# A change to a kernel

A Trainium2 kernel in raw Bass. Each change is traced through the code before it is run; then its result is given, and at the end why.

## The inputs

The reference program's inputs, by name, type and shape:

~~~text
L0_attn_inputs: float32 [8, 512, 256]
L0_attn_W_qkv: float32 [256, 4096]
L0_attn_W_out: float32 [2048, 256]
L0_ffn_alpha: float32 []
L0_ffn_w_gate: float32 [256, 8]
L0_ffn_b_gate: float32 [8]
L0_ffn_W1m: float32 [256, 1024]
L0_ffn_b1m: float32 [1024]
L0_ffn_W2m: float32 [1024, 256]
L0_ffn_b2m: float32 [256]
L0_ffn_W1e: float32 [8, 256, 1024]
L0_ffn_b1e: float32 [8, 1024]
L0_ffn_W2e: float32 [8, 1024, 256]
L0_ffn_b2e: float32 [8, 256]
L1_attn_W_write: float32 [256, 256]
L1_attn_W_read: float32 [256, 256]
L1_attn_decay: float32 [4]
L1_attn_log_alpha: float32 [4]
L1_ffn_g1: float32 [256]
L1_ffn_g2: float32 [256]
L1_ffn_wq: float32 [256, 256]
L1_ffn_wk: float32 [256, 64]
L1_ffn_wv: float32 [256, 64]
L1_ffn_wo: float32 [256, 256]
L1_ffn_gate: float32 [256, 4]
L1_ffn_w1: float32 [4, 256, 768]
L1_ffn_w2: float32 [4, 768, 256]
L1_ffn_w3: float32 [4, 256, 768]
~~~

## The kernel

This version passes the check below. Parts that the changes do not touch are left out, as marked.

~~~python
import numpy as np
import concourse.bass as bass
from concourse import mybir
from contextlib import ExitStack
F32 = mybir.dt.float32
F32R = mybir.dt.float32r
ALU = mybir.AluOpType
ACT = mybir.ActivationFunctionType
AX = mybir.AxisListType
SEQ = 512
D = 256
NP = 16
class Line:
    def __init__(self, counts):
        self.ops = []
        self.passed = {}
        self.counts = counts
        self.last = None
    def wait(self, *tokens):
        for tok in tokens:
            if tok is None:
                continue
            sem, val = tok
            if self.passed.get(sem.name, 0) < val:
                self.passed[sem.name] = val
                self.ops.append(lambda e, s=sem, v=val: e.wait_ge(s, v))
    def do(self, fn, sem=None, wait=(), by=1):
        self.wait(*wait)
        if sem is None:
            self.ops.append(fn)
            return None
        self.counts[sem.name] = self.counts.get(sem.name, 0) + by
        self.ops.append(lambda e: fn(e).then_inc(sem, by))
        self.last = (sem, self.counts[sem.name])
        return self.last
# ... lines 36 to 38 left out
def phase1(nc, NB, x_d, wqkv_d, wout_d, rel_d, id_d, wg_d, bg_d, al_d, xh_d, xl_d, s0_d, idx_d, cw_d):
    NG = NB * NP
    counts = {}
    with ExitStack() as ctx:
        def sb(name, shape, dt=F32):
            return ctx.enter_context(nc.sbuf_tensor("a_" + name, shape, dt))
        def sem(name):
            return nc.alloc_semaphore(name="a_" + name)
# ... lines 47 to 62 left out
        X = sb("X", [128, 4, D])
# ... lines 64 to 73 left out
        WG = sb("WG", [128, 2, 8])
# ... lines 75 to 82 left out
        s_out = sem("out")
        s_const = sem("const")
        s_wh, s_wl = sem("wh"), sem("wl")
        s_bn, s_rs, s_xn = sem("bn"), sem("rs"), sem("xn")
        s_xt, s_xhi, s_xlo = sem("xt"), sem("xhi"), sem("xlo")
# ... lines 88 to 92 left out
        s_t, s_pta, s_ptv = sem("t"), sem("pta"), sem("ptv")
        s_pv, s_oh, s_ol = sem("pv"), sem("oh"), sem("ol")
        s_xm, s_g, s_ga, s_gi, s_gs = sem("xm"), sem("g"), sem("ga"), [sem(f"gi{i}") for i in range(3)], sem("gs")
        s_g2 = sem("g2")
        s_f, s_so = sem("f"), [sem("so0"), sem("so1")]
        SP, PE, DVE, AC, PO = (Line(counts) for _ in range(5))
        T = {}
# ... lines 100 to 118 left out
        chunks = [("q", 0), ("k", 0), ("v", 0), ("o", 0), ("q", 1), ("o", 1), ("k", 1), ("v", 1),
                  ("q", 2), ("o", 2), ("q", 3), ("o", 3), ("k", 2), ("v", 2), ("q", 4), ("o", 4),
                  ("q", 5), ("o", 5), ("k", 3), ("v", 3), ("q", 6), ("o", 6), ("q", 7), ("o", 7)]
        stage = [SO[:, 0:2, :], SO[:, 2:4, :]] + [PT[:, i, :].rearrange("p (a b) -> p a b", a=2) for i in range(4)]
        def w_slot(n):
            return n if n < 4 else n % 2
        def load_w(n):
            kind, j = chunks[n]
            sl = w_slot(n)
            prev = [m for m in range(n) if w_slot(m) == sl]
            free = [T["wl", chunks[prev[-1]]]] if prev else []
            free += [T["wh", chunks[prev[-1]]]] if prev else []
            T["w", n] = SP.do(lambda e: e.dma_start(stage[sl], w_src(kind, j)), s_in[2 + sl], free, by=16)
# ... lines 132 to 135 left out
            T["wh", ch] = PO.do(lambda e: e.tensor_scalar(hi, stage[sl], 1.0, 1.0, ALU.mult, ALU.mult),
                                s_wh, [T["w", n]])
# ... lines 138 to 141 left out
            T["wl", ch] = DVE.do(lambda e: e.tensor_tensor(lo, stage[sl], hi.bitcast(F32), ALU.subtract),
                                 s_wl, [T["w", n], T["wh", ch]])
# ... lines 144 to 190 left out
        def three(out, stat, mov, kts, sem_, waits, first=True, last=True):
# ... lines 192 to 263 left out
        TUNITS = [[(0, 0)], [(0, 1), (0, 3)], [(0, 2), (1, 2)], [(1, 0)], [(1, 1), (1, 3)]]
# ... lines 265 to 423 left out
            def dv(fn, *w):
                return DVE.do(fn, s_ga, w)
# ... lines 426 to 461 left out
        late = []
# ... lines 463 to 539 left out
def phase2(nc, NB, xh_d, xl_d, idx_d, cw_d, al_d, w1m_d, b1m_d, w2m_d, b2m_d, w1e_d, b1e_d, w2e_d, b2e_d, x_d, s0_d,
           x1_d, xn_d, rs_d):
    NT = NB * 24
    LEAD = 2
    counts = {}
    with ExitStack() as ctx:
        def sb(name, shape, dt=F32):
            return ctx.enter_context(nc.sbuf_tensor("b_" + name, shape, dt))
        def sem(name):
            return nc.alloc_semaphore(name="b_" + name)
# ... lines 550 to 559 left out
        S1 = sb("S1", [128, 2, 1024])
# ... lines 561 to 567 left out
        YO = sb("YO", [128, 2, 4, D])
# ... lines 569 to 579 left out
        AL = sb("AL", [128, 2])
        IX = sb("IX", [1, NB * 8], mybir.dt.uint32)
        ps = [ctx.enter_context(nc.psum_tensor(f"b_ps{i}", [128, 512], F32)) for i in range(7)]
# ... lines 583 to 587 left out
        s_cw, s_al, s_ix, s_xn = sem("cw"), sem("al"), sem("ix"), sem("xn")
# ... lines 589 to 591 left out
        s_o2, s_th, s_x1, s_bn, s_rs, s_sq, s_r2, s_hf, s_o3 = (sem(n) for n in (
            "o2", "th", "res", "bn", "rs", "sq", "r2", "hf", "o3"))
        s_wh, s_wl, s_a, s_bb = sem("wh"), sem("wl"), sem("a"), sem("bb")
        s_m1, s_ge, s_hh, s_hl, s_m2, s_yo = sem("m1"), sem("ge"), sem("hh"), sem("hl"), sem("m2"), sem("yo")
        SP, PE, DVE, AC, PO = (Line(counts) for _ in range(5))
        T = {}
# ... lines 598 to 605 left out
        def expert(e, b, k):
            if (b, k) not in picked:
                picked[b, k] = e.value_load(IX[0:1, 8 * b + k:8 * b + k + 1], min_val=0, max_val=7)
            return picked[b, k]
        picked = {}
        def load_w(w):
            b, k = order[w]
            w1 = [T.get(("stage1",)), T["ix"]]
            w2 = [T.get(("stage2",)), T["ix"]]
            if k == 0:
                T["w1", w] = SP.do(lambda e: e.dma_start(S1[:, :, :], w1m_d.rearrange("(t p) n -> p t n", p=128)),
                                   s_w[0], w1, by=16)
                T["w2", w] = SP.do(lambda e: e.dma_start(S2[:, :, :], w2m_d.rearrange("(t p) n -> p t n", p=128)),
                                   s_w[1], w2, by=16)
                T["b1", w] = SP.do(lambda e: e.dma_start(B1[:, 4, :], b1m_d), s_b1[4], by=16)
                T["b2", w] = SP.do(lambda e: e.dma_start(B2[:, 4, :], b2m_d.partition_broadcast(128)),
                                   s_b2[4], by=16)
                return
            sl = 2 * (b % 2) + k - 1
            T["w1", w] = SP.do(lambda e: e.dma_start(
                S1[:, :, :], w1e_d[bass.ds(expert(e, b, k - 1), 1), :, :].rearrange(
                    "a (t p) n -> p (a t) n", p=128)), s_w[0], w1, by=16)
            T["w2", w] = SP.do(lambda e: e.dma_start(
                S2[:, :, :], w2e_d[bass.ds(expert(e, b, k - 1), 1), :, :].rearrange(
                    "a (t p) n -> p (a t) n", p=128)), s_w[1], w2, by=16)
            T["b1", w] = SP.do(lambda e: e.dma_start(
                B1[:, sl, :], b1e_d[bass.ds(expert(e, b, k - 1), 1), :, :].rearrange("a p n -> p (a n)")),
                s_b1[sl], [T.get(("ge", (b - 2) * 24 + 8 * k + 7))], by=16)
            T["b2", w] = SP.do(lambda e: e.dma_start(
                B2[:, sl, :], b2e_d[bass.ds(expert(e, b, k - 1), 1), :].partition_broadcast(128)),
                s_b2[sl], [T.get(("bb", b - 2))], by=16)
# ... lines 637 to 648 left out
                T["wh", w, c] = PO.do(lambda e: e.tensor_scalar(h, st, 1.0, 1.0, ALU.mult, ALU.mult), s_wh,
                                      [T["w1", w], last1])
                T["wl", w, c] = DVE.do(lambda e: e.tensor_tensor(l, st, h.bitcast(F32), ALU.subtract), s_wl,
                                       [T["wh", w, c], last1])
# ... lines 653 to 658 left out
                T["wh", w, c] = PO.do(lambda e: e.tensor_scalar(h, st, f, 1.0, ALU.mult, ALU.mult), s_wh,
                                      [T["w2", w], ft, last2])
                T["wl", w, c] = DVE.do(lambda e: e.scalar_tensor_tensor(
                    out=l, in0=st, scalar=f, in1=h.bitcast(F32), op0=ALU.mult, op1=ALU.subtract), s_wl,
                    [T["wh", w, c], last2])
# ... lines 664 to 667 left out
        def mm1(n):
# ... lines 669 to 673 left out
            waits = [T["x", b], T["wh", v, j // 2], T["wl", v, j // 2], T.get(("ge", n - 3))]
            q = 0
            for kt in range(2):
                for a, m in ((h, Xh), (h, Xl), (l, Xh)):
                    tok = PE.do(lambda e, a=a, m=m, kt=kt, q=q: e.matmul(
                        pH[n % 3][:, :], a[:, kt, js], m[:, b % 2, kt, :], start=q == 0, stop=q == 5),
                        s_m1 if q == 5 else None, waits)
# ... lines 681 to 690 left out
            T["hh", n] = PO.do(lambda e: e.tensor_scalar(HH[:, n % 3, :], H[:, n % 3, :], 1.0, 1.0,
                                                         ALU.mult, ALU.mult), s_hh,
                               [T["ge", n], T.get(("m2", n - 3))])
            T["hl", n] = DVE.do(lambda e: e.tensor_tensor(HL[:, n % 3, :], H[:, n % 3, :],
                                                          HH[:, n % 3, :].bitcast(F32), ALU.subtract), s_hl,
                                [T["hh", n], T.get(("m2", n - 3))])
        def mm2(n):
# ... lines 698 to 701 left out
            waits = [T["hh", n], T["hl", n], T["wh", v, 4 + j // 2], T["wl", v, 4 + j // 2]]
            if n % 24 == 0:
                waits.append(T.get(("yo", b - 2)))
            for i in range(4):
                ts = slice(128 * i, 128 * i + 128)
                out = pY[b % 2][i // 2][:, 256 * (i % 2):256 * (i % 2) + 256]
                for q, (a, m) in enumerate(((HH, h), (HH, l), (HL, h))):
                    st = n % 24 == 0 and i % 2 == 0 and q == 0
                    sp = n % 24 == 23 and q == 2
                    tok = PE.do(lambda e, a=a, m=m, out=out, ts=ts, st=st, sp=sp: e.matmul(
                        out, a[:, n % 3, ts], m[:, j, :], start=st, stop=sp, skip_group_check=True),
                        s_m2 if i == 3 and q == 2 else None, waits)
# ... lines 714 to 826 left out
        for step in sorted(tail):
            tail[step](NB - 1)
        T["o3"] = SP.do(lambda e: e.dma_start(rs_d, R2[:, :, :]), s_o3, [T["r2", NB - 1]], by=16)
        SP.wait(*[T["y", b] for b in range(max(0, NB - 2), NB)], T["o2", NB - 1], T["o3"])
# ... lines 831 to 836 left out
GROUPS = ((0, 6), (6, 2))
def place(gr):
    per = [n * SEQ + 128 for _, n in GROUPS]
    tiles = [n * SEQ * 2 // 128 + 3 for _, n in GROUPS]
    return per[gr], 4 * sum(per[:gr]), tiles[gr], sum(tiles[:gr])
ROUTED = sum(4 * place(g)[0] for g in range(len(GROUPS)))
TILES = sum(place(g)[2] for g in range(len(GROUPS)))
# ... lines 844 to 856 left out
    gate=[(102, ())], route=[(108, ())])
# ... lines 858 to 860 left out
def phase3(nc, NB, xn_d, rs_d, cos_d, sin_d, msk_d, mkt_d, pos_d, id_d, tri_d, g1_d, g2_d, wq_d, wk_d, wv_d, wo_d, gate_d,
# ... lines 862 to 866 left out
    with ExitStack() as ctx:
        def sb(name, shape, dt=F32):
            return ctx.enter_context(nc.sbuf_tensor("c_" + name, shape, dt))
        def sem(name):
            return nc.alloc_semaphore(name="c_" + name)
# ... lines 872 to 874 left out
        PT = sb("PT", [128, NPT, SEQ])
        QA = sb("QA", [128, 4, 16, 64], F32R)
        KA = sb("KA", [128, 4, 6, 64], F32R)
# ... lines 878 to 888 left out
        AT = sb("AT", [128, 4, D])
# ... lines 890 to 929 left out
        WG = sb("WG", [128, 4, 2])
        RW = sb("RW", [128, 4, 2])
        RWI = sb("RWI", [128, 4, 2], mybir.dt.uint32)
# ... lines 933 to 941 left out
        ps = [ctx.enter_context(nc.psum_tensor(f"c_ps{i}", [128, 512], F32)) for i in range(8)]
# ... lines 943 to 945 left out
        (s_c, s_w, s_tab) = (sem(n) for n in ("c", "w", "tab"))
        s_xa, s_xd, s_xe = sem("xa"), sem("xd"), sem("xe")
        s_xt, s_xh, s_xl = sem("xt"), sem("xh"), sem("xl")
# ... lines 949 to 951 left out
        s_st, s_ex, s_mk, s_pv, s_os = (sem(n) for n in ("st", "ex", "mk", "pv", "os"))
# ... lines 953 to 955 left out
        s_xf, s_gl, s_g, s_ga, s_ps, s_sc, s_z = sem("xf"), sem("gl"), sem("g"), sem("ga"), sem("ps"), sem("sc"), sem("z")
        s_dv, s_v2, s_ds, s_ar, s_av, s_rh, s_rl, s_dr, s_s1 = (sem(n) for n in (
            "dv", "v2", "ds", "ar", "av", "rh", "rl", "dr", "s1"))
        s_o1, s_o2, s_o3, s_o4 = (sem(n) for n in ("o1", "o2", "o3", "o4"))
        SP, PE, DVE, AC, PO = (Line(counts) for _ in range(5))
        T = {}
        G = T.get
# ... lines 963 to 966 left out
        def load_tok(dst, src, b, sem_, *w):
            return SP.do(lambda e: e.dma_start(dst, src[rows(b), :].rearrange("(t p) d -> p t d", p=128)), sem_, w,
# ... lines 969 to 989 left out
        to = ld(15, st_o.rearrange("p (a b) -> p a b", a=2), wo_d.rearrange("(t p) n -> p t n", p=128))
# ... lines 991 to 998 left out
        def pool(fn, sem_=s_c, *w):
            return PO.do(fn, sem_, w)
# ... lines 1001 to 1015 left out
        for kt in range(2):
# ... lines 1017 to 1051 left out
                T["xl", b, kt] = DVE.do(lambda e: e.tensor_tensor(lo, pX[m][:, :], hi.bitcast(F32), ALU.subtract),
                                        s_xl, [T["xh", b, kt], T["z1"]] + old)
# ... lines 1054 to 1059 left out
        def three(out, stat, mov, kts, sem_, waits, start=True, stop=True):
            n = 0
            for kt in kts:
                sh, sl = stat(kt)
                mh, ml = mov(kt)
                for a, c in ((sh, mh), (sh, ml), (sl, mh)):
                    st, sp = start and n == 0, stop and n == 3 * len(kts) - 1
                    tok = PE.do(lambda e, a=a, c=c, st=st, sp=sp: e.matmul(
                        out, a, c, start=st, stop=sp, skip_group_check=True),
                        sem_ if n == 3 * len(kts) - 1 else None, waits if n == 0 else ())
# ... lines 1070 to 1074 left out
        def a2(b, i):
# ... lines 1076 to 1079 left out
            def after():
# ... lines 1081 to 1091 left out
                T["v", b, i] = AC.do(lambda e: e.activation(
                    VP[:, b % 3, i, :, 0:16], pX[m][:, 320:384].rearrange("p (h d) -> p h d", d=16), ACT.Copy,
                    scale=r), s_v, [t, T["vone"], G(("pv", 4 * (b - 3) + 3))])
# ... lines 1095 to 1113 left out
        def a3(b, kind, a):
            m = bank()
            for i in range(4):
                if kind == "q":
                    src = QA[:, i, 2 * a:2 * a + 2, :].rearrange("p h d -> p (h d)")
                else:
                    c = 3 * (a // 2) + a % 2
                    src = KA[:, i, c:c + 2, :].rearrange("p h d -> p (h d)")
# ... lines 1122 to 1136 left out
                T["kt", H, x, 1] = DVE.do(lambda e: e.tensor_copy(KT[64:128, H % 3, 1 - x, 1, :], pX[m][64:128, :]),
                                          s_kt, w)
                free[m] = [T["kt", H, x, 0], T["kt", H, x, 1]]
            return after
        def group(tile3, tile2, tile1, tile0):
            out = []
            for a in range(2):
                for h in range(2):
                    out += [[(a, h, tile3, 0)], [(a, h, tile2, 0), (a, h, tile0, 384)]]
            return out + [[(0, h, tile1, 0), (1, h, tile1, 256)] for h in range(2)]
        UNITS = group(3, 2, 1, 0)
        TUNITS = group(0, 1, 2, 3)
# ... lines 1149 to 1224 left out
        def c_pv(g, ks):
            b, j = divmod(g, 4)
            for k in ks:
                for q in range(4):
                    u, c = pt_at[q // 2, q % 2, k]
                    n = 10 * g + u
                    last = k == 3 and q == 3
# ... lines 1232 to 1241 left out
        def e1(b, j):
# ... lines 1243 to 1248 left out
            def after():
                src = pX[m][:, :].rearrange("p (i h d) -> p i h d", i=4, h=4)
                rc = DVE.do(lambda e: e.reciprocal(RC[:, :, :], src[:, :, :, 16:17].rearrange(
                    "p i h o -> p i (h o)")), s_rc, [tok, G("atl")])
                dst = AT[:, :, 64 * j:64 * j + 64].rearrange("p i (h d) -> p i h d", d=16)
# ... lines 1254 to 1349 left out
        def chain(steps):
            last = [G("gend")]
            def go(i):
                for k in range(i, min(i + 3, len(steps))):
                    st = steps[k]
# ... lines 1355 to 1364 left out
        def e_route(b):
# ... lines 1366 to 1375 left out
            last = b + 1 in ends
            def after():
# ... lines 1378 to 1383 left out
                steps = [
# ... lines 1385 to 1393 left out
                if last:
# ... lines 1395 to 1399 left out
                    if gr + 1 < len(GROUPS):
                        per, base, _, _ = place(gr + 1)
# ... lines 1402 to 1429 left out
        def d_v(b, half):
# ... lines 1431 to 1436 left out
            def after():
                dst = V2[:, 2 * half:2 * half + 2, :].rearrange("p a b -> p (a b)")
# ... lines 1439 to 1442 left out
        def d_scores(b, p, u):
            n = (b * 2 + p) * 5 + u
            m = bank()
            wait = xtoks(b) + free[m]
            for q, (h, k, c) in enumerate(LUNITS[u]):
# ... lines 1448 to 1451 left out
                tok = three(pX[m][:, c:c + w], lambda kt: (XTh[r, p, s], XTl[r, p, s]),
                            lambda kt: (XTh[r, p, t], XTl[r, p, t]), (0,),
                            s_ds, wait, start=q == 0)
                wait = [tok] if u == 2 else ()
# ... lines 1456 to 1465 left out
        def d_av(b, p, ks):
            for k in ks:
                for h in range(2):
                    u, c = l_at[h, k]
                    hh = 2 * p + h
                    last = k == 3 and h == 1
# ... lines 1472 to 1506 left out
        fns = dict(a1=a1, a2=a2, a3=a3, d_v=d_v, ds=d_scores, reads=d_reads, mt=m_trans, e1=e1, e2=e2, wo=e_wo,
                   gate=e_gate, route=e_route)
# ... lines 1509 to 1513 left out
        for slot, _, fn, a in sorted(want):
# ... lines 1515 to 1529 left out
        first = min(slots)
        for s in range(first, max(slots) + 2):
# ... lines 1532 to 1536 left out
            for step in ORDER:
# ... lines 1538 to 1545 left out
                if step == "H":
                    for f in todo:
                        nxt = f()
                        if nxt:
                            waiting.append(nxt)
                if step == "V":
                    if 0 <= gc < 4 * NB:
                        if uc == 11:
                            c_pv(gc, (0,))
                        if uc == 12:
                            c_pv(gc, (1, 2, 3))
                            waiting.append(lambda gc=gc: c_out(gc))
                    for fn, a in more.get(s, []):
                        fn(*a)
                        if fn is d_av and a[2][-1] == 3:
                            waiting.append(lambda a=a: (d_hi(a[0], a[1]), lambda: d_lo(a[0], a[1]))[1])
                if step == "M" and s in slots:
                    fn, a = slots[s]
                    waiting.append(fns[fn](*a))
# ... lines 1565 to 1567 left out
        SP.wait(T["o5"], T["rt", NB - 1], T["o2", NB - 1], T["o1", NB - 1], T["sc", NB - 1], T["zd"])
# ... lines 1569 to 1574 left out
def phase4(nc, xs_d, cnt_d, row_d, wgt_d, tt_d, x1_d, s1_d, x2_d, y_d, w1_d, w2_d, w3_d, g2_d, out_d, s_out):
    NT = TILES
    counts = {}
    with ExitStack() as ctx:
        def sb(name, shape, dt=F32):
            return ctx.enter_context(nc.sbuf_tensor("d_" + name, shape, dt))
        def sem(name):
            return nc.alloc_semaphore(name="d_" + name)
        WAh = sb("WAh", [128, 4, 2, 1536], F32R)
        WAl = sb("WAl", [128, 4, 2, 1536], F32R)
        W2h = sb("W2h", [128, 4, 6, D], F32R)
        W2l = sb("W2l", [128, 4, 6, D], F32R)
        NSG, NXS, NYS = 4, 3, 2
        SG = sb("SG", [128, NSG, 2, D])
        XS = sb("XS", [128, NXS, D])
        Xh = sb("Xh", [128, 2, 2, 128], F32R)
        Xl = sb("Xl", [128, 2, 2, 128], F32R)
        S = sb("S", [128, 2, 768])
        H = sb("H", [128, 2, 768])
# ... lines 1594 to 1601 stand in the diff
        ID = sb("ID", [128, 128])
        G2 = sb("G2", [128, 2])
        TT = sb("TT", [128, 64])
        PW = sb("PW", [128, 12])
        CN = sb("CN", [128, 2, 4])
        TE = sb("TE", [128, 2, 4])
        SE = sb("SE", [128, 2, 4])
        DE = sb("DE", [128, 2, 4])
        ROW = sb("ROW", [128, 32, 2])
        IX = sb("IX", [128, 32, 2], mybir.dt.uint32)
        WG = sb("WG", [128, 32, 2])
        PK = sb("PK", [1, 2, 5])
        PKI = sb("PKI", [1, 2, 5], mybir.dt.uint32)
        RWI = sb("RWI", [1, 2, 64], mybir.dt.uint32)
# ... lines 1616 to 1632 stand in the diff
        def ld(i, dst, src):
            return SP.do(lambda e: e.dma_start(dst, src), s_c[i], by=16)
        t_cn = ld(0, CN[:, :, :].rearrange("p a b -> p (a b)"), cnt_d.partition_broadcast(128))
        t_tt = ld(1, TT[:, :], tt_d[:, 0:64])
        t_pw = ld(2, PW[:, :], tt_d[:, 64:76])
        T["g2"] = ld(3, G2[:, :], g2_d)
        T["id"] = ld(4, ID[:, :], tt_d[:, 76:204])
        PER = 9
        chunks = []
        for ex in range(4):
            chunks += [(1, ex, 0), (1, ex, 1), (3, ex, 0), (3, ex, 1), (1, ex, 2), (3, ex, 2),
                       (2, ex, 0), (2, ex, 1), (2, ex, 2)]
        def parts(kind, ex, c):
            if kind == 2:
                r = slice(2 * c, 2 * c + 2)
                src = w2_d[ex, 256 * c:256 * c + 256, :].rearrange("(t p) n -> p t n", p=128)
                return W2h[:, ex, r, :], W2l[:, ex, r, :], src
# ... lines 1650 to 1733 stand in the diff
        def load_x(t):
            g, i = tile(t)
            def go(e):
                v = e.value_load(RWI[0:1, g, i:i + 1], min_val=0, max_val=ROUTED - 128)
                return e.dma_start(XS[:, t % NXS, :], xs_d[bass.ds(v, 128), :])
            T["xs", t] = SP.do(go, s_xs[t % NXS], [G(("xt", t - NXS)), T["rwi", g]], by=16)
        now = {}
        def expert(e, t):
            g, i = tile(t)
            if i % 12 == 0:
                now["pk"] = e.value_load(PKI[0:1, g, i // 12:i // 12 + 1], min_val=0, max_val=4 ** 12 - 1)
            now[t] = (now["pk"] >> (2 * (i % 12))) & 3
        def x_trans(t):
            for kt in range(2):
                T["xt", t] = PE.do(lambda e, kt=kt: e.transpose(
                    pX[:, 128 * kt:128 * kt + 128],
                    XS[:, t % NXS, 128 * kt:128 * kt + 128], ID[:, :]), s_xt,
                    [T["id"], T["xs", t], G(("xh", t - 1)), G(("xl", t - 1))])
        def x_split(t):
            src = pX[:, 0:256]
            h, l = (x[:, t % 2, :, :].rearrange("p a b -> p (a b)") for x in (Xh, Xl))
            T["xh", t] = AC.do(lambda e: e.activation(h, src, ACT.Copy), s_xh, [T["xt", t], G(("m1", t - 2, 2))])
            T["xl", t] = DVE.do(lambda e: e.tensor_tensor(l, src, h.bitcast(F32), ALU.subtract), s_xl,
# ... lines 1757 to 1772 stand in the diff
                for kt in range(2):
                    for x, w in ((Xh, WAh), (Xl, WAh), (Xh, WAl)):
                        tok = PE.do(lambda e, x=x, w=w, kt=kt, q=q, c=c: e.matmul(
                            bank(t, c)[:, :], x[:, t % 2, kt, :],
                            w[:, bass.ds(now[t], 1), kt, 512 * c:512 * c + 512].rearrange("p a b -> p (a b)"),
                            start=q == 0, stop=q == 5), s_m1 if q == 5 else None, waits)
                        waits = []
                        q += 1
                T["m1", t, c] = tok
        def act(t):
            s, h = S[:, t % 2, :], H[:, t % 2, :]
            a = AC.do(lambda e: e.activation(s[:, 0:512], bank(t, 0)[:, :], ACT.Silu), s_si,
                      [T["m1", t, 0], G(("h", t - 2, 1))])
# ... lines 1786 to 1795 left out
        def h_trans(t):
            for j in range(6):
                c, r = divmod(j, 4)
                tok = PE.do(lambda e, j=j, c=c, r=r: e.transpose(
                    pH[c][:, 128 * r:128 * r + 128], H[:, t % 2, 128 * j:128 * j + 128], ID[:, :]),
                    s_ht if j in (3, 5) else None,
                    [T["h", t, c], G(("hh", t - 1, c)), G(("hl", t - 1, c))])
                if tok:
                    T["ht", t, c] = tok
        def h_split(t):
            for c in range(2):
                n = (4, 2)[c]
                src = pH[c][:, 0:128 * n]
                h, l = (x[:, t % 2, 4 * c:4 * c + n, :].rearrange("p a b -> p (a b)") for x in (Hh, Hl))
                T["hh", t, c] = AC.do(lambda e, h=h, src=src: e.activation(h, src, ACT.Copy), s_hh,
                                      [T["ht", t, c], G(("m2", t - 2))])
# ... lines 1812 to 1817 stand in the diff
            for j in range(6):
                for x, w in ((Hh, W2h), (Hl, W2h), (Hh, W2l)):
                    tok = PE.do(lambda e, x=x, w=w, j=j, q=q: e.matmul(
                        out, x[:, t % 2, j, :], w[:, bass.ds(now[t], 1), j, :].rearrange("p a b -> p (a b)"),
                        start=q == 0, stop=q == 17, skip_group_check=True), s_m2 if q == 17 else None, waits)
                    waits = []
                    q += 1
            T["m2", t] = tok
        def y_out(t):
            T["y", t] = AC.do(lambda e: e.activation(YS[:, t % NYS, :], pY[:, 0:256], ACT.Copy), s_y, [T["m2", t], G(("ys", t - NYS))])
# ... lines 1828 to 1888 stand in the diff
            if t >= 0:
                h_trans(t)
                h_split(t)
            for _ in range(3):
# ... lines 1893 to 1921 stand in the diff
        block.tensor(PE.play)
        block.vector(DVE.play)
        block.scalar(AC.play)
        block.gpsimd(PO.play)
def build(nc, A, out):
    def scratch(name, shape, dt=F32):
        return nc.dram_tensor(name, shape, dt, kind="Internal").ap()
    NB = 8
    xh, xl = scratch("t_xh", [NB, 128, 2, SEQ]), scratch("t_xl", [NB, 128, 2, SEQ])
    s0, idx, cw = scratch("t_s0", [NB * SEQ, D]), scratch("t_idx", [NB, 8], mybir.dt.uint32), scratch("t_cw", [NB, 2])
    x1, xn, rs = scratch("t_x1", [NB * SEQ, D]), scratch("t_xn", [NB * SEQ, D]), scratch("t_rs", [128, NB, 4])
    s1, x2 = scratch("t_s1", [NB * SEQ, D]), scratch("t_x2", [NB * SEQ, D])
    xs, cnt = scratch("t_xs", [ROUTED, D]), scratch("t_cnt", [1, 8])
    row, wgt = scratch("t_row", [128, 4 * NB, 2]), scratch("t_wgt", [128, 4 * NB, 2])
    y = [scratch(f"t_y{g}", [128 * place(g)[2], D]) for g in range(len(GROUPS))]
    s_out = [nc.alloc_semaphore(name="out0"), nc.alloc_semaphore(name="out1")]
# ... lines 1938 to 1967 left out
def kernel(L0_attn_inputs, L0_attn_W_qkv, L0_attn_W_out, L0_ffn_alpha, L0_ffn_w_gate, L0_ffn_b_gate, L0_ffn_W1m,
# ... lines 1969 to 1976 left out
    ins = dict(
# ... lines 1978 to 1983 left out
        g2=arr(arr(L1_ffn_g2, (2, 128)).T), wq=arr(L1_ffn_wq), wk=arr(L1_ffn_wk), wv=arr(L1_ffn_wv),
# ... lines 1985 to 1987 left out
    A = {n: nc.dram_tensor("i_" + n, a.shape, F32, kind="ExternalInput").ap() for n, a in ins.items()}
# ... lines 1989 to 1992 left out
~~~

## The check

Each version is built for the chip and then run in the instruction-level simulator with its race detector on. The run must end, and the outputs must be finite and agree with the reference within bounds. A version can fail by a data race, a semaphore race, a deadlock, NaN or inf, wrong values, a read of memory that it has not written, or a refusal by the build. The simulator fills memory that was never written with NaN and refuses most reads of bytes that still belong to an earlier tile. The race detector takes semaphore waits and drains, with what follows from them, as order. Queue order serves between TensorE's matmuls and transposes, except in the row-tile case below; on another engine it does not order a compute instruction's write after an earlier compute instruction's read, whatever the distance. It also counts as data races, when nothing orders them, two engines on one PSUM bank and 32-partition quadrant, reads included; two matmuls from different row tiles of one tiling mode into one bank and quadrant; and two Pool instructions in which different Q7 cores both read or both write the same 16 partitions, the cores being counted from each operand's start partition. A wait on an engine's compute instruction covers its earlier compute instructions. Most reads of SBUF or PSUM bytes last written under another tensor's name are refused, padding included.

## Change 1, to the kernel above

~~~diff
--- before.py
+++ after.py
@@ -1594,8 +1594,7 @@
         Hh = sb("Hh", [128, 2, 6, 128], F32R)
         Hl = sb("Hl", [128, 2, 6, 128], F32R)
         YS = sb("YS", [128, NYS, D])
-        Y0 = sb("Y0", [128, 2, 2, D])
-        Y1 = sb("Y1", [128, 2, 2, D])
+        Y = sb("Y", [128, 4, 2, D])
         X2 = sb("X2", [128, 2, 2, D])
         X1 = sb("X1", [128, 2, 2, D])
         S1 = sb("S1", [128, 2, 2, D])
@@ -1616,17 +1615,19 @@
         ps = [ctx.enter_context(nc.psum_tensor(f"d_ps{i}", [128, 512], F32)) for i in range(8)]
         NM = 4
         pM, pH, pX, pY = ps[0:NM], ps[4:6], ps[6], ps[7]
-        L = X1[0:1, 0, :, :].rearrange("p a b -> p (a b)")[:, 0:384].rearrange("p (a b) -> p a b", b=64)
+        L = X1[0:1, 0, :, :].rearrange("p a b -> p (a b)")[:, 0:320].rearrange("p (a b) -> p a b", b=64)
+        L3 = S1[0:1, 0, :, :].rearrange("p a b -> p (a b)")[:, 0:384].rearrange("p (m k t) -> p m k t", m=2, k=3)
         CMP = X1[:, 1, 1, 64:128].rearrange("p (a b) -> p a b", b=2)
-        CM = X1[:, 1, 0, 0:192].rearrange("p (a b c) -> p a b c", a=2, b=4)
+        NCM = 4 * max(n for _, n in GROUPS)
+        CM = X1[:, 1, 0, 0:8 * NCM].rearrange("p (a b c) -> p a b c", a=2, b=4)
         s_c = [sem(f"c{i}") for i in range(8)]
-        s_sg = [sem(f"sg{i}") for i in range(NSG)]
+        s_sg = [sem(f"sg{i}") for i in range(9 + NSG)]
         s_xs = [sem(f"xs{i}") for i in range(NXS)]
         s_ys = [sem(f"ys{i}") for i in range(NYS)]
-        s_rs = [[sem(f"r{n}{i}") for i in range(2)] for n in range(3)]
-        s_ga = [sem("ga0"), sem("ga1")]
-        s_wh, s_wl, s_t, s_xt, s_xh, s_xl, s_m1, s_si, s_h, s_ht, s_hh, s_hl, s_m2, s_y, s_o, s_g = (sem(n) for n in (
-            "wh", "wl", "t", "xt", "xh", "xl", "m1", "si", "h", "ht", "hh", "hl", "m2", "y", "o", "g"))
+        s_rs = [[sem(f"r{n}{i}") for i in range(4)] for n in range(3)]
+        s_ga = [sem(f"ga{i}") for i in range(8)]
+        s_wp, s_wq, s_wl, s_t, s_xt, s_xh, s_xl, s_m1, s_si, s_h, s_ht, s_hh, s_hl, s_m2, s_y, s_o, s_g = (sem(n) for n in (
+            "wp", "wq", "wl", "t", "xt", "xh", "xl", "m1", "si", "h", "ht", "hh", "hl", "m2", "y", "o", "g"))
         SP, PE, DVE, AC, PO = (Line(counts) for _ in range(5))
         T = {}
         G = T.get
@@ -1650,84 +1651,101 @@
             src = (w1_d if kind == 1 else w3_d)[ex, :, 256 * c:256 * c + 256].rearrange("(t p) n -> p t n", p=128)
             at = 256 * c + (0, 512)[kind == 3] if c < 2 else 1024 + (0, 256)[kind == 3]
             return WAh[:, ex, :, at:at + 256], WAl[:, ex, :, at:at + 256], src
+        first = [x[:, i, :, :] for x in (SG, Y) for i in range(4)] + [X2[:, 0, :, :]]
+        def stage(n):
+            return first[n] if n < PER else SG[:, (n - PER) % NSG, :, :]
         def load_w(n):
-            src = parts(*chunks[n])[2]
-            T["w", n] = SP.do(lambda e: e.dma_start(SG[:, n % NSG, :, :], src), s_sg[n % NSG],
-                              [G(("wh", n - NSG)), G(("wl", n - NSG))], by=16)
+            src, dst = parts(*chunks[n])[2], stage(n)
+            if n < PER:
+                T["w", n] = SP.do(lambda e: e.dma_start(dst, src), s_sg[n], by=16)
+                return
+            last = n - NSG if n >= PER + NSG else n - PER
+            T["w", n] = PO.do(lambda e: e.dma_start(dst, src), s_sg[PER + (n - PER) % NSG],
+                              [T["wl", last]], by=16)
         def split_w(n):
             kind = chunks[n][0]
             h, l, _ = parts(*chunks[n])
             for kt in range(2):
                 f = 1.0 if kind == 2 else G2[:, kt:kt + 1]
-                st = SG[:, n % NSG, kt, :]
+                st = stage(n)[:, kt, :]
                 hk, lk = h[:, kt, :], l[:, kt, :]
-                a = PO.do(lambda e, f=f, st=st, hk=hk: e.tensor_scalar(hk, st, f, 1.0, ALU.mult, ALU.mult), s_wh,
-                          [T["w", n], T["g2"]])
-                T["wl", n] = DVE.do(lambda e, f=f, st=st, hk=hk, lk=lk: e.scalar_tensor_tensor(
-                    out=lk, in0=st, scalar=f, in1=hk.bitcast(F32), op0=ALU.mult, op1=ALU.subtract), s_wl,
-                    [T["w", n], T["g2"], a])
-                T["wh", n] = a
-            if n + NSG < len(chunks):
+                w = [T["w", n], T["g2"]]
+                def scale(out, sem_, f=f, st=st):
+                    return PO.do(lambda e: e.tensor_scalar(out, st, f, 1.0, ALU.mult, ALU.mult), sem_, w)
+                if n < PER:
+                    a = scale(hk, s_wp)
+                    T["wl", n] = DVE.do(lambda e, f=f, st=st, hk=hk, lk=lk: e.scalar_tensor_tensor(
+                        out=lk, in0=st, scalar=f, in1=hk.bitcast(F32), op0=ALU.mult, op1=ALU.subtract), s_wl, w + [a])
+                else:
+                    scale(hk, s_wq)
+                    if kind != 2:
+                        scale(st, s_wq)
+                    T["wl", n] = PO.do(lambda e, st=st, hk=hk, lk=lk: e.tensor_tensor(
+                        lk, st, hk.bitcast(F32), ALU.subtract), s_wp, [PO.last])
+            if PER <= n and n + NSG < len(chunks):
                 load_w(n + NSG)
-        def dv(fn, *w):
-            return DVE.do(fn, s_t, w)
+        steps = []
+        def dv(fn, *w, to=()):
+            steps.append((fn, w, to))
+        def run(n):
+            for fn, w, to in steps[:n]:
+                T["step"] = DVE.do(fn, s_t, (G("step"),) + w)
+                for key in to:
+                    T[key] = T["step"]
+            del steps[:n]
         def tables():
-            t = dv(lambda e: e.tensor_scalar(CN[:, :, :], CN[:, :, :], 1.0 / 128, None, ALU.mult), t_cn)
-            t = dv(lambda e: e.tensor_tensor(CM[:, :, :, :], CN[:, :, :].unsqueeze(3).to_broadcast([128, 2, 4, 24]),
-                                             TT[:, 0:24].unsqueeze(1).unsqueeze(1).to_broadcast([128, 2, 4, 24]),
-                                             ALU.is_gt), t, t_tt)
-            t = te = dv(lambda e: e.tensor_reduce(TE[:, :, :], CM[:, :, :, :], AX.X, ALU.add), t)
-            t = dv(lambda e: e.memset(SE[:, :, 0:1], 0.0), t)
-            for k in range(1, 4):
-                t = dv(lambda e, k=k: e.tensor_tensor(SE[:, :, k:k + 1], SE[:, :, k - 1:k], TE[:, :, k - 1:k],
-                                                      ALU.add), t)
-            l = [L[0:1, i, :] for i in range(6)]
-            def group(g, t):
-                per, base, _, _ = place(g)
-                t = dv(lambda e: e.tensor_copy(l[1], TT[0:1, :]), t)
-                t = dv(lambda e: e.memset(l[0], 0.0), t)
-                for k in range(1, 4):
-                    t = dv(lambda e, k=k: e.tensor_scalar(l[2], TT[0:1, :], SE[0:1, g, k:k + 1], None, ALU.is_ge), t)
-                    t = dv(lambda e, k=k: e.tensor_tensor(l[0], l[0], l[2], ALU.add), t)
-                    t = dv(lambda e, k=k: e.tensor_scalar(l[3], l[2], TE[0:1, g, k - 1:k], None, ALU.mult), t)
-                    t = dv(lambda e, k=k: e.tensor_tensor(l[1], l[1], l[3], ALU.subtract), t)
-                t = dv(lambda e: e.tensor_scalar(l[3][:, 0:1], TE[0:1, g, 3:4], -1.0, 0.0, ALU.add, ALU.max), t)
-                t = dv(lambda e: e.tensor_scalar(l[4], l[2], -64.0, 64.0, ALU.mult, ALU.add), t)
-                t = dv(lambda e: e.tensor_scalar(l[3], l[2], l[3][:, 0:1], None, ALU.mult), t)
-                t = dv(lambda e: e.tensor_tensor(l[4], l[4], l[3], ALU.add), t)
-                t = dv(lambda e: e.tensor_tensor(l[1], l[1], l[4], ALU.min), t)
-                t = dv(lambda e: e.tensor_scalar(l[5], l[0], float(per), float(base), ALU.mult, ALU.add), t)
-                t = dv(lambda e: e.scalar_tensor_tensor(out=l[5], in0=l[1], scalar=128.0, in1=l[5], op0=ALU.mult,
-                                                        op1=ALU.add), t)
-                t = T["rwi", g] = dv(lambda e: e.tensor_copy(RWI[0:1, g, :], l[5]), t)
-                t = dv(lambda e: e.tensor_tensor(l[4][:, 0:60].rearrange("p (a b) -> p a b", b=12),
-                                                 l[0][:, 0:60].rearrange("p (a b) -> p a b", b=12),
-                                                 PW[0:1, :].unsqueeze(1).to_broadcast([1, 5, 12]), ALU.mult), t, t_pw)
-                t = dv(lambda e: e.tensor_reduce(PK[0:1, g, :], l[4][:, 0:60].rearrange("p (a b) -> p a b", b=12),
-                                                 AX.X, ALU.add), t)
-                T["pki", g] = dv(lambda e: e.tensor_copy(PKI[0:1, g, :], PK[0:1, g, :]), t)
-            for g in range(2):
-                group(g, T["pki", g - 1] if g else t)
-            T["tab"] = T["pki", 1]
+            dv(lambda e: e.tensor_scalar(CN[:, :, :], CN[:, :, :], 1.0 / 128, None, ALU.mult), t_cn)
+            dv(lambda e: e.tensor_tensor(CM[:, :, :, :], CN[:, :, :].unsqueeze(3).to_broadcast([128, 2, 4, NCM]),
+                                             TT[:, 0:NCM].unsqueeze(1).unsqueeze(1).to_broadcast([128, 2, 4, NCM]),
+                                             ALU.is_gt), t_tt)
+            dv(lambda e: e.tensor_reduce(TE[:, :, :], CM[:, :, :, :], AX.X, ALU.add))
+            dv(lambda e: e.tensor_copy(SE[:, :, 0:1], TE[:, :, 0:1]))
+            for k in range(1, 3):
+                dv(lambda e, k=k: e.tensor_tensor(SE[:, :, k:k + 1], SE[:, :, k - 1:k], TE[:, :, k:k + 1],
+                                                      ALU.add))
+        def table(g):
+            l = [L[0:1, i, :] for i in range(5)]
+            per, base, _, _ = place(g)
+            iota = TT[0:1, :].unsqueeze(1).to_broadcast([1, 3, 64])
+            dv(lambda e: e.tensor_tensor(L3[:, 0, :, :], iota,
+                                             SE[0:1, g, 0:3].unsqueeze(2).to_broadcast([1, 3, 64]), ALU.is_ge))
+            dv(lambda e: e.tensor_tensor(L3[:, 1, :, :], L3[:, 0, :, :],
+                                             TE[0:1, g, 0:3].unsqueeze(2).to_broadcast([1, 3, 64]), ALU.mult))
+            dv(lambda e: e.tensor_reduce(l[0], L3[:, 0, :, :].rearrange("p k t -> p t k"), AX.X, ALU.add))
+            dv(lambda e: e.tensor_reduce(l[1], L3[:, 1, :, :].rearrange("p k t -> p t k"), AX.X, ALU.add))
+            dv(lambda e: e.tensor_scalar(l[3][:, 0:1], TE[0:1, g, 3:4], -1.0, 0.0, ALU.add, ALU.max))
+            dv(lambda e: e.tensor_scalar(l[4], L3[:, 0, 2, :], -64.0, 64.0, ALU.mult, ALU.add))
+            dv(lambda e: e.scalar_tensor_tensor(out=l[4], in0=L3[:, 0, 2, :], scalar=l[3][:, 0:1], in1=l[4],
+                                                    op0=ALU.mult, op1=ALU.add))
+            dv(lambda e: e.tensor_tensor(l[1], TT[0:1, :], l[1], ALU.subtract))
+            dv(lambda e: e.tensor_tensor(l[1], l[1], l[4], ALU.min))
+            dv(lambda e: e.tensor_scalar(l[2], l[0], float(per), float(base), ALU.mult, ALU.add))
+            dv(lambda e: e.scalar_tensor_tensor(out=l[2], in0=l[1], scalar=128.0, in1=l[2], op0=ALU.mult,
+                                                    op1=ALU.add))
+            dv(lambda e: e.tensor_copy(RWI[0:1, g, :], l[2]), to=[("rwi", g)])
+            dv(lambda e: e.tensor_tensor(l[4][:, 0:60].rearrange("p (a b) -> p a b", b=12),
+                                             l[0][:, 0:60].rearrange("p (a b) -> p a b", b=12),
+                                             PW[0:1, :].unsqueeze(1).to_broadcast([1, 5, 12]), ALU.mult), t_pw)
+            dv(lambda e: e.tensor_reduce(PK[0:1, g, :], l[4][:, 0:60].rearrange("p (a b) -> p a b", b=12),
+                                             AX.X, ALU.add))
+            dv(lambda e: e.tensor_copy(PKI[0:1, g, :], PK[0:1, g, :]), to=[("pki", g)])
         def positions():
-            def group(g, b0, nb, t):
+            def group(g, b0, nb):
                 per, base, _, _ = place(g)
                 r, c = ROW[:, 4 * b0:4 * (b0 + nb), :], CMP[:, 4 * b0:4 * (b0 + nb), :]
                 for k in range(3):
-                    t = dv(lambda e, k=k: e.tensor_scalar(DE[:, g, k:k + 1], TE[:, g, k:k + 1], 128.0, float(-per),
-                                                          ALU.mult, ALU.add), t)
-                t = dv(lambda e: e.tensor_copy(c, r), t, T["row"])
-                t = dv(lambda e: e.tensor_scalar(r, r, float(-base), None, ALU.add), t)
+                    dv(lambda e, k=k: e.tensor_scalar(DE[:, g, k:k + 1], TE[:, g, k:k + 1], 128.0, float(-per),
+                                                          ALU.mult, ALU.add))
+                dv(lambda e: e.tensor_copy(c, r), T["row"])
+                dv(lambda e: e.tensor_scalar(r, r, float(-base), None, ALU.add))
                 for k in range(3):
                     x = X1[:, 1, 1, 0:8 * nb].rearrange("p (a b) -> p a b", b=2)
-                    t = dv(lambda e, k=k, x=x: e.tensor_scalar(x, c, float(base + per * (k + 1)), DE[:, g, k:k + 1],
-                                                               ALU.is_ge, ALU.mult), t)
-                    t = dv(lambda e, x=x: e.tensor_tensor(r, r, x, ALU.add), t)
-                return t
-            t = T["tab"]
+                    dv(lambda e, k=k, x=x: e.tensor_scalar(x, c, float(base + per * (k + 1)), DE[:, g, k:k + 1],
+                                                               ALU.is_ge, ALU.mult))
+                    dv(lambda e, x=x: e.tensor_tensor(r, r, x, ALU.add))
             for g, (b0, nb) in enumerate(GROUPS):
-                t = group(g, b0, nb, t)
-            T["ix"] = dv(lambda e: e.tensor_copy(IX[:, :, :], ROW[:, :, :]), t)
+                group(g, b0, nb)
+            dv(lambda e: e.tensor_copy(IX[:, :, :], ROW[:, :, :]), to=["ix"])
         def tile(t):
             g = max(g for g in range(len(GROUPS)) if t >= place(g)[3])
             return g, t - place(g)[3]
@@ -1757,16 +1775,22 @@
                                 [T["xh", t], G(("m1", t - 2, 2))])
         def bank(t, c):
             return pM[(3 * t + c) % NM]
+        def weights(t, n):
+            PE.wait(T["wl", n - 1])
+            PE.ops.append(lambda e: e.wait_ge(s_wp, now[t] * (2 * PER) + 2 * n))
         def mm1(t):
             g, i = tile(t)
-            PE.wait(T["pki", g])
-            PE.ops.append(lambda e: expert(e, t))
-            if t < place(0)[2]:
-                n = 2 * PER
-                PE.ops.append(lambda e: e.wait_ge(s_wh, now[t] * n + n))
-                PE.ops.append(lambda e: e.wait_ge(s_wl, now[t] * n + n))
+            if t:
+                PE.wait(T["pki", g])
+                PE.ops.append(lambda e: expert(e, t))
+            if 0 < t < place(0)[2]:
+                weights(t, PER)
             waits = [T["xh", t], T["xl", t]]
+            if t == place(0)[2]:
+                waits.append(T["wl", len(chunks) - 1])
             for c in range(3):
+                if t == 0:
+                    weights(t, (2, 4, 6)[c])
                 last = 3 * t + c - NM
                 waits += [G(("rd", last)), G(("rd2", last))]
                 q = 0
@@ -1812,6 +1836,8 @@
                 T["hl", t, c] = DVE.do(lambda e, h=h, l=l, src=src: e.tensor_tensor(
                     l, src, h.bitcast(F32), ALU.subtract), s_hl, [T["hh", t, c], G(("m2", t - 2))])
         def mm2(t):
+            if t == 0:
+                weights(t, PER)
             waits = [T["hh", t, 1], T["hl", t, 1], G(("y", t - 1))]
             out = pY[:, 0:256]
             q = 0
@@ -1828,61 +1854,78 @@
             g, i = tile(t)
             T["ys", t] = SP.do(lambda e: e.dma_start(y_d[g][128 * i:128 * i + 128, :], YS[:, t % NYS, :]),
                                s_ys[t % NYS], [T["y", t]], by=16)
+        n0, NU = place(0)[2], 2 * (GROUPS[0][1] + GROUPS[1][1])
+        N0 = 2 * GROUPS[0][1]
+        def res(u, n):
+            if u < N0 + 2:
+                return (X2, S1, X1)[n][:, u % 2, :, :]
+            return WAh[:, u - N0 - 2, 0, 512 * n:512 * n + 512].bitcast(F32).rearrange("p (a b) -> p a b", a=2)
         def res_load(u):
-            k = u % 2
-            for n, (dst, src, last) in enumerate(((X2, x2_d, "out"), (S1, s1_d, "o1"), (X1, x1_d, "o2"))):
-                T["res", n, u] = SP.do(lambda e, dst=dst, src=src: e.dma_start(
-                    dst[:, k, :, :], src[256 * u:256 * u + 256, :].rearrange("(t p) d -> p t d", p=128)),
-                    s_rs[n][k], [T["ix"], G((last, u - 2))], by=16)
+            for n, (src, last) in enumerate(((x2_d, "out"), (s1_d, "o1"), (x1_d, "o2"))):
+                w = [T["ix"], T["wl", PER - 1], G((last, u - 2))] if u < N0 + 2 else [T["m1", NT - 1, 2]]
+                T["res", n, u] = SP.do(lambda e, n=n, src=src: e.dma_start(
+                    res(u, n), src[256 * u:256 * u + 256, :].rearrange("(t p) d -> p t d", p=128)),
+                    s_rs[n][u % 2 + (0 if u < N0 + 2 else 2)], w, by=16)
+        def place_y(u, s):
+            return (Y, SG)[u % 4 // 2][:, 2 * (u % 2) + s, :, :]
         def gather(u):
             g = max(g for g in range(len(GROUPS)) if u >= 2 * GROUPS[g][0])
             last = place(g)[3] + place(g)[2] - 1
             for i in range(2):
-                for s, dst in ((0, Y0), (1, Y1)):
-                    T["ga", u] = PO.do(lambda e, i=i, s=s, dst=dst: e.indirect_dma_start(
-                        dst[:, u % 2, i, :], None, y_d[g][:, :],
-                        bass.IndirectOffsetOnAxis(ap=IX[:, 2 * u + i, s:s + 1], axis=0)), s_ga[u % 2],
-                        [T["ix"], T["ys", last], T["ys", last - 1], G(("acc", u - 2))], by=16)
+                for s in range(2):
+                    dst = place_y(u, s)
+                    T["ga", u, i] = PO.do(lambda e, i=i, s=s, dst=dst: e.indirect_dma_start(
+                        dst[:, i, :], None, y_d[g][:, :],
+                        bass.IndirectOffsetOnAxis(ap=IX[:, 2 * u + i, s:s + 1], axis=0)), s_ga[2 * (u % 4) + i],
+                        [T["ix"], T["wl", len(chunks) - 1], T["ys", last], T["ys", last - 1], G(("acc", u - 4))],
+                        by=16)
         def combine(u):
-            k = u % 2
-            for s, y in ((0, Y0), (1, Y1)):
-                for i in range(2):
-                    acc = X2[:, k, i, :]
-                    w = [T["ga", u], T["res", 0, u], T["wg"]] + ([G(("acc0", u))] if s else [])
-                    t = DVE.do(lambda e, i=i, s=s, y=y, acc=acc: e.scalar_tensor_tensor(
-                        out=acc, in0=y[:, k, i, :], scalar=WG[:, 2 * u + i, s:s + 1], in1=acc, op0=ALU.mult,
-                        op1=ALU.add), s_o, w)
-                T["acc0", u] = t
-            T["acc", u] = t
-            A, X, R = (x[:, k, :, :] for x in (X2, X1, S1))
-            T["g", u] = AC.do(lambda e: e.activation(A, A, ACT.Silu), s_g, [T["acc", u]])
-        def finish(u):
-            k = u % 2
-            A, X, R = (x[:, k, :, :] for x in (X2, X1, S1))
+            acc = res(u, 0)
+            for i in range(2):
+                T["acc", u, i] = None
+                for s in range(2):
+                    y = place_y(u, s)
+                    T["acc", u] = T["acc", u, i] = DVE.do(lambda e, i=i, s=s, y=y: e.scalar_tensor_tensor(
+                        out=acc[:, i, :], in0=y[:, i, :], scalar=WG[:, 2 * u + i, s:s + 1], in1=acc[:, i, :],
+                        op0=ALU.mult, op1=ALU.add), s_o, [T["ga", u, i], T["res", 0, u], T["wg"], T["acc", u, i]])
+        def gate(u, part=slice(0, 2)):
+            A = res(u, 0)[:, part, :]
+            T["g", u] = AC.do(lambda e: e.activation(A, A, ACT.Silu), s_g,
+                              [T["acc", u, i] for i in range(2)[part]])
+        def finish(u, part=slice(0, 2)):
+            A, R, X = (res(u, n)[:, part, :] for n in range(3))
             t = T["o1", u] = DVE.do(lambda e: e.tensor_tensor(A, A, R, ALU.mult), s_o, [T["g", u], T["res", 1, u]])
             T["o2", u] = DVE.do(lambda e: e.tensor_tensor(A, A, X, ALU.add), s_o, [t, T["res", 2, u]])
-            T["out", u] = SP.do(lambda e: e.dma_start(
-                out_d[256 * u:256 * u + 256, :].rearrange("(t p) d -> p t d", p=128), A), s_out[k], [T["o2", u]], by=16)
-        for n in range(NSG):
+            rows = slice(256 * u + 128 * part.start, 256 * u + 128 * part.stop)
+            T["out", u] = SP.do(lambda e: e.dma_start(out_d[rows, :].rearrange("(t p) d -> p t d", p=128), A),
+                                s_out[u % 2], [T["o2", u]], by=16)
+        for n in range(PER):
             load_w(n)
         T["row"] = ld(5, ROW[:, :, :], row_d)
         T["wg"] = ld(6, WG[:, :, :], wgt_d)
         tables()
+        table(0)
+        run(len(steps))
+        table(1)
+        positions()
         done = 0
         for t in range(NXS):
             load_x(t)
         for n in range(PER):
             split_w(done)
             done += 1
-        x_trans(0)
-        x_split(0)
-        x_trans(1)
-        x_split(1)
-        n0, NU = place(0)[2], 2 * (GROUPS[0][1] + GROUPS[1][1])
-        N0 = 2 * GROUPS[0][1]
-        when = {}
-        for u in range(N0):
-            when.setdefault(n0 + 1 + u * (NT - n0 - 2) // N0, []).append(u)
+            if n == 2:
+                PE.wait(T["pki", 0])
+                PE.ops.append(lambda e: expert(e, 0))
+                x_trans(0)
+                x_split(0)
+        for n in range(PER, PER + NSG):
+            load_w(n)
+        when = {2 * n0 + 1 + u * (2 * (NT - n0) - 5) // (N0 - 1): u for u in range(N0)}
+        def unit(h):
+            for late, fn in ((5, finish), (4, gate), (3, combine), (1, res_load), (0, gather)):
+                if h - late in when:
+                    fn(when[h - late])
         for t in range(-1, NT):
             if t >= 0 and t + NXS < NT:
                 load_x(t + NXS)
@@ -1893,29 +1936,31 @@
                 if done < len(chunks):
                     split_w(done)
                     done += 1
-            if t == 1:
-                positions()
             if t + 1 < NT:
                 mm1(t + 1)
                 act(t + 1)
-            if 0 <= t and t + 2 < NT:
+            if t > 0:
+                run(4)
+            if t + 2 < NT:
                 x_trans(t + 2)
                 x_split(t + 2)
+            unit(2 * t)
             if t >= 0:
                 mm2(t)
                 y_out(t)
-            for u in when.get(t - 1, []):
-                finish(u)
-            for u in when.get(t, []):
-                combine(u)
-            for u in when.get(t + 1, []):
-                gather(u)
-                res_load(u)
+            unit(2 * t + 1)
+        for h in range(2 * NT, 2 * NT + 4):
+            unit(h)
+        res_load(N0)
+        res_load(N0 + 1)
         for u in range(N0, NU):
-            res_load(u)
+            if u + 2 < NU:
+                res_load(u + 2)
             gather(u)
             combine(u)
-            finish(u)
+            for part in (slice(0, 1), slice(1, 2)) if u + 1 == NU else (slice(0, 2),):
+                gate(u, part)
+                finish(u, part)
         SP.wait(*[T["out", u] for u in (NU - 2, NU - 1)])
         block = ctx.enter_context(nc.Block())
         block.sync(SP.play)
~~~

### Trace

1. Inventory, in diff order.
   - Y0 and Y1 become Y [128,4,2,256].
   - L shrinks to 320 columns of X1. L3 takes 384 columns of S1 partition 0. CM is sized by NCM.
   - s_sg grows to 13, s_rs to 3x4, s_ga to 8. s_wh becomes s_wp and s_wq.
   - `stage(n)`: chunks 0-8 go to SG 0-3, Y 0-3 and X2[:,0]; later chunks go to SG[(n-9)%4], loaded from the Pool queue.
   - `split_w`: chunks from 9 on are split wholly on Pool, partly in place.
   - `dv` queues steps and `run` emits them. SE becomes inclusive sums. `table(g)` replaces the loops.
   - PE waits move into `weights`. res, gather, combine, gate and finish get new slots and a half-tile schedule.

2. Space and semaphores. Y0+Y1 was 2 x 4096 B per partition, and Y is 4 x 2 x 256 x 4 = 8192 B, so growth is zero. Semaphores in this phase: 8+13+3+2+12+8+17 = 63, which is 22 more than before. Whether earlier phases free theirs is in left-out lines. By the printed lines nothing exceeds the count.

3. Tables. SE[k] was the exclusive prefix for k=1..3; now SE[0]=TE[0] and SE[k]=SE[k-1]+TE[k] for k=1,2, the same three numbers. `L3[:, 0, k, :]` is the old l[2] for k+1. Its sum is the expert, and the sum of L3[:,1] is the amount subtracted. Shapes are [1,3,64] on both sides, and 2x3x64 = 384 matches the slice. NCM = 4x6 = 24, as before. L (320 columns of slot 0), CM (slot 1, first 192), the temporary x and CMP in X1 do not overlap. Every step waits on `G("step")`, so reuse of l[1] and l[4] on DVE is ordered. Values agree.

4. Are the deferred tokens present when used? tables and table(0) are emitted at once, giving rwi 0 and pki 0. Remaining are 15 steps for table(1) and 11+11+1 for positions: 38 steps. `run(4)` from t=1 empties them at t=10. n0 = 51 and NT = 70; rwi 1 is first used by load_x(51) at t=48, pki 1 by mm1(51), and ix by the gather at h=103. All exist by then. `T["row"]` is set before `positions()`.

5. Staging of chunks 0-8. Each has its own semaphore. Chunk 9 loads SG[0] and waits `T["wl", 0]`, a DVE token whose instruction waited on Pool's kt=1 scale, so both readers of SG[0] are done. Chunk 13 waits wl 9, chunk 35 waits wl 31. Chunks 4-8 lie in Y and X2[:,0]; res_load waits `T["wl", PER - 1]`, and gather waits ix, issued later on DVE, plus wl 35 on Pool. These reuses hold.

6. PE's waits. s_wp receives 2 per chunk for chunks 0-8 (18), then 2 per chunk from Pool's subtraction. Expert e is complete at 18e+18, which is `now*18 + 2*9`. For expert 0 the low halves come from DVE, covered by `PE.wait(T["wl", n-1])`. At t=0, columns 0:512 need chunks 0,1; 512:1024 need 2,3; 1024:1536 need 4,5. Thresholds 4, 8 and 12 match. If tile 0 belongs to expert 1, PE waits for 22; Pool's splits depend on no PE token but that of tile 0's transposes (through DVE's wl 3), which PE issues before this wait, so no cycle arises.

7. Pool split of chunk 9, kind 1, kt=0. `w = [T["w", n], T["g2"]]`. The order on Pool is:
   - `scale(hk, s_wq)`: reads st = SG[:,0,0,:], writes hk.
   - `scale(st, s_wq)`: reads st and writes the same st, with the same list w.
   - `tensor_tensor(lk, st, hk)`: waits `[PO.last]`, the token of the second scale.

   Does anything order the second instruction's write of SG[:,0,0,:] after the first one's read of it? The returned token of `scale(hk, s_wq)` is dropped. For the second scale, both entries of w are already in `PO.passed`, so `Line.wait` emits no wait at all. The two instructions stand adjacent on Pool with no semaphore between them.

8. Could queue order supply it? The detector does not take queue order on a non-TensorE engine as ordering a compute instruction's write after an earlier compute instruction's read, at any distance. The Trainium skill's GPSIMD Engine Reference says each Q7 core starts the next instruction when its own share is done, and that consecutive Pool instructions are not a barrier between cores. Each core would keep to its own 16 partitions here, so values would probably survive, but the check wants a wait or drain. The wait on `PO.last` is placed on the third instruction, after the write in question, and cannot order the pair. Under the stated rule this is an unordered read/write pair on SG. It recurs for kt=1 and for every chunk of kind 1 or 3 from 9 on. The replaced code never wrote the staging tile from Pool.

9. Values in that split: st becomes st*f in fp32 and lk = st*f - hk, as before. kind 2 has f=1.0 and skips the in-place scale. The arithmetic is sound; only the order is missing.

10. Tail schedule. The keys of `when` are 103+3u, 103 to 136. Stages fall at +0, +1, +3, +4 and +5, the last at 141, within 2NT+3 = 143. res_load u at 3u+1 comes after finish u-2 at 3u-1. Gather u at 3u waits acc u-4. Group 0's gathers wait ys 50 and 49, that group's last use of each YS semaphore. s_ga has one semaphore per (u%4, i), with both DMAs counted in the final token. Closed.

11. Final res for u=14,15 lands in WAh[:,0..1,0,0:1536] after `T["m1", NT - 1, 2]`, the last PE read of WAh. The Pool writes and DVE reads there precede it through PE's waits on wl. `finish` orders its in-place steps through g, o1 and res. Halves of u=15 touch separate rows.

12. Weighing. Tables, thresholds, slots and the tail close. The one open place is `scale(st, s_wq)` behind `scale(hk, s_wq)` without a wait. It does not depend on data or schedule and is first met at chunk 9. Forecast: the race detector is expected to report a write-after-read race on SG between two Pool instructions.

Verdict before the run: it fails with a data race (chance of passing: 8 in 100).

### Result

The version passed the check.

## Why change 1 passed

A near version was refused by the build:

~~~text
ValueError: I-56866: Engine Pool is invalid for TensorScalarPtr instruction. Must be DVE. A scalar_tensor_tensor runs only on the Vector engine (DVE), and the compiler refuses the program. Use nc.vector.scalar_tensor_tensor
  line 1954, in phase4: block.gpsimd(PO.play)
  line 38, in play: op(e)
  line 33, in <lambda>: self.ops.append(lambda e: fn(e).then_inc(sem, by))
  line 1675, in <lambda>: T["wl", n] = lows.do(lambda e, f=f, st=st, hk=hk, lk=lk: e.scalar_tensor_tensor(
~~~

From that version to this one (the hunks that bear on the fault; 6 others are left out):

~~~diff
--- before.py
+++ after.py
@@ -1662,19 +1662,25 @@
             last = n - NSG if n >= PER + NSG else n - PER
             T["w", n] = PO.do(lambda e: e.dma_start(dst, src), s_sg[PER + (n - PER) % NSG],
-                              [T["wh", last], T["wl", last]], by=16)
+                              [T["wl", last]], by=16)
         def split_w(n):
             kind = chunks[n][0]
             h, l, _ = parts(*chunks[n])
-            lows, sh, sl = (DVE, s_wp, s_wl) if n < PER else (PO, s_wq, s_wp)
             for kt in range(2):
                 f = 1.0 if kind == 2 else G2[:, kt:kt + 1]
                 st = stage(n)[:, kt, :]
                 hk, lk = h[:, kt, :], l[:, kt, :]
-                a = PO.do(lambda e, f=f, st=st, hk=hk: e.tensor_scalar(hk, st, f, 1.0, ALU.mult, ALU.mult), sh,
-                          [T["w", n], T["g2"]])
-                T["wl", n] = lows.do(lambda e, f=f, st=st, hk=hk, lk=lk: e.scalar_tensor_tensor(
-                    out=lk, in0=st, scalar=f, in1=hk.bitcast(F32), op0=ALU.mult, op1=ALU.subtract), sl,
-                    [T["w", n], T["g2"], a])
-                T["wh", n] = a
+                w = [T["w", n], T["g2"]]
+                def scale(out, sem_, f=f, st=st):
+                    return PO.do(lambda e: e.tensor_scalar(out, st, f, 1.0, ALU.mult, ALU.mult), sem_, w)
+                if n < PER:
+                    a = scale(hk, s_wp)
+                    T["wl", n] = DVE.do(lambda e, f=f, st=st, hk=hk, lk=lk: e.scalar_tensor_tensor(
+                        out=lk, in0=st, scalar=f, in1=hk.bitcast(F32), op0=ALU.mult, op1=ALU.subtract), s_wl, w + [a])
+                else:
+                    scale(hk, s_wq)
+                    if kind != 2:
+                        scale(st, s_wq)
+                    T["wl", n] = PO.do(lambda e, st=st, hk=hk, lk=lk: e.tensor_tensor(
+                        lk, st, hk.bitcast(F32), ALU.subtract), s_wp, [PO.last])
             if PER <= n and n + NSG < len(chunks):
                 load_w(n + NSG)
~~~

The easiest place to break is the split of chunks 9 and later, now wholly on Pool. The near version issued `out=lk, in0=st, scalar=f, in1=hk.bitcast(F32)` through `lows.do`, with `lows` being `PO`. The build refused it: `scalar_tensor_tensor` runs only on DVE. That rule comes from the message.

This version keeps `scalar_tensor_tensor` on DVE for `n < PER`. Otherwise Pool uses two forms that the build accepted: `scale(st, s_wq)` multiplies the staging tile in place, then `e.tensor_tensor(lk, st, hk.bitcast(F32), ALU.subtract)` waits on `[PO.last]`. Kind 2 has factor 1.0 and skips the in-place scale, so the low half keeps its value.

No wait separates the read of `st` in `scale(hk, s_wq)` from the write in `scale(st, s_wq)`. The run reported no race there. The likely reason, which no message names, is that the second instruction itself reads exactly the bytes it overwrites.

For the chip, the Trainium skill's GPSIMD Engine Reference says that a core starts the next instruction after finishing its own share. Both instructions take `st` from start partition 0 over the same 128 partitions, so each core overwrites only partitions it has itself finished reading. A chip run is not run.

The trace in hindsight. Step 8 went wrong, and step 12 carried its conclusion into the forecast. The facts in step 7 are right: `scale(hk, s_wq)` drops its token, and `w` adds no wait before `scale(st, s_wq)`. Step 8 then applied the check's sentence about a write after an earlier read as if it had to yield a report, although the second scale is itself a reader of the same `st`. The pass and the literal sentence disagree for this pair, and no printed line explains the detector's choice.

Step 8 did hold the chip argument, that each core keeps to its own 16 partitions, but called it only "probably" safe. The identical start partition and extent of `st` in both instructions closes it under the skill page.

No step asked whether Pool may run each new compute form. Step 9 checked only the arithmetic. The split by `if n < PER`, with `scalar_tensor_tensor` only under `DVE.do`, was the line to quote. The counts of 63 semaphores, 38 steps, tile totals 51 and 70, and keys 103 to 136 recount correctly.

To carry over. When a fused operation moves from DVE to Pool, check that Pool may run each instruction form. For an in-place Pool step after a Pool read of the same tile, check before forecasting a race whether the step itself reads and overwrites exactly the bytes that were read; for the chip, compare start partitions and extents core by core.
